# A change to a kernel

A Trainium2 kernel in raw Bass. Each change is traced through the code before it is run; then its result is given, and at the end why.

## The inputs

From the reference program:

~~~python
kernel_name = 'mk_gps_d1_gnn_r8_8e0326'
~~~

The reference program's inputs, by name, type and shape:

~~~text
x: float32 [384, 1024]
src: int32 [6528]
dst: int32 [6528]
edge_type_5: int32 [6528]
L0_gnn_edge_type_weights: float32 [4]
L0_gnn_wq: float32 [1024, 1024]
L0_gnn_bq: float32 [1024]
L0_gnn_wk: float32 [1024, 1024]
L0_gnn_bk: float32 [1024]
L0_gnn_wv: float32 [1024, 1024]
L0_gnn_bv: float32 [1024]
L0_gnn_wiq: float32 [1024, 1024]
L0_gnn_biq: float32 [1024]
L0_gnn_wik: float32 [1024, 1024]
L0_gnn_bik: float32 [1024]
L0_gnn_wiv: float32 [1024, 1024]
L0_gnn_biv: float32 [1024]
L0_gnn_wo: float32 [1024, 1024]
L0_gnn_bo: float32 [1024]
L0_mix_Wqkv: float32 [1024, 3072]
L0_mix_W1: float32 [64, 64]
L0_mix_b1: float32 [64]
L0_mix_W2: float32 [64, 1]
L0_mix_b2: float32 [1]
L0_mix_Wout: float32 [1024, 1024]
L0_mix_bout: float32 [1024]
L0_ffn_q_node_w: float32 [15, 1024]
L0_ffn_q_node_b: float32 [15]
L0_ffn_q_w1: float32 [16, 1024, 64]
L0_ffn_q_b1: float32 [16, 64]
L0_ffn_q_w2: float32 [16, 64, 1024]
L0_ffn_q_b2: float32 [16, 1024]
L0_ffn_k_node_w: float32 [15, 1024]
L0_ffn_k_node_b: float32 [15]
L0_ffn_k_w1: float32 [16, 1024, 64]
L0_ffn_k_b1: float32 [16, 64]
L0_ffn_k_w2: float32 [16, 64, 1024]
L0_ffn_k_b2: float32 [16, 1024]
L0_ffn_v_node_w: float32 [15, 1024]
L0_ffn_v_node_b: float32 [15]
L0_ffn_v_w1: float32 [16, 1024, 64]
L0_ffn_v_b1: float32 [16, 64]
L0_ffn_v_w2: float32 [16, 64, 1024]
L0_ffn_v_b2: float32 [16, 1024]
~~~

## The kernel

This version passes the check below. Parts that the changes do not touch are left out, as marked.

~~~python
from contextlib import ExitStack
import concourse.bass as bass
from concourse import mybir
F32 = mybir.dt.float32
F32R = mybir.dt.float32r
BF16 = mybir.dt.bfloat16
I32 = mybir.dt.int32
ALU = mybir.AluOpType
ACT = mybir.ActivationFunctionType
AX_X = mybir.AxisListType.X
P = 128
N = 384
D = 1024
NT = N // P
KT = D // P
MB = 256
GROUPS = D // MB
# ... lines 18 to 20 left out
ET = E // P
LEAVES = 16
# ... lines 23 to 25 left out
FFN_SCALE = D ** -0.5
# ... lines 27 to 30 left out
U_OUT = U_GNN + 3 * GROUPS
# ... lines 32 to 70 left out
        self.eng, self.sem, self.n, self.it, self.per = eng, sem, 0, None, 0
# ... lines 72 to 74 left out
        assert self.n - self.base == self.per, (self.n - self.base, self.per)
        self.n, self.it = self.base + self.per * turns, None
    def done(self, ins):
        self.n += 1
        ins.then_inc(self.sem, 1)
        self.eng.wait_ge(self.sem, self.n if self.it is None else self.it * self.per + self.n)
def fill_of(n):
    late = n.base >= U_FFN
    return Index(2 * n.base + PRE + (LN_FILLS - 2 * GROUPS if late else 0), n.it, 2 * n.step)
OUT_FILL0 = fill_of(Index(U_SORT)).value()
# ... lines 85 to 90 stand in the diff
    return Index(T_MIX0 + 14 * g.base + k, g.it, 14 * g.step)
T_GNN0 = 14 * GROUPS
def t_gnn(g, h, t):
    return Index(T_GNN0 + 14 * g.base + 3 * h + t + h // 2)
def t_inv(g, pair):
    return Index(T_GNN0 + 14 * g.base + 7 * pair + 6)
T_FFN0 = T_GNN0 + 14 * GROUPS
def hi_turn(f):
    r = f - T_GNN0
    return f if r < 0 else f - 2 * (r // 14) - (r % 14 > 6)
# ... lines 101 to 106 left out
def pv_gnn(g, h):
    return Index(PV_GNN0 + 4 * g.base + h, g.it, 4 * g.step)
PV_NODE = PV_GNN0 + 4 * GROUPS
PV_SEL = PV_NODE + 2
def s_of(kind, g, h, t):
    return Index((0 if kind == "mix" else 12 * GROUPS) + 12 * g.base + 3 * h + t, g.it, 12 * g.step)
S_FFN0 = 24 * GROUPS
def o_turn(o):
    b = o.base
    return b - PV_GNN0 + 4 * GROUPS + 1 if b >= PV_GNN0 else 4 * (b // 6) + b % 6 - 1
# ... lines 117 to 123 stand in the diff
        def region(name, kib, *layouts):
            made = []
            for layout in layouts:
                with ExitStack() as s:
                    made.append([s.enter_context(nc.sbuf_tensor(n, sh, dt)) for n, sh, dt in layout])
            sb(name, [P, int(kib * 256)], F32)
            return made
        def sem(name):
            return ctx.enter_context(nc.semaphore(name))
        ident = sb("ident", [P, P], F32)
# ... lines 134 to 139 left out
        (w4_hi,), (_, act_hi), (_, w1_raw, w1_hi, w1_lo, row_e), (_, mask01), (_, mask0, diag), \
            (_, oTm_hi, oTg_hi, y_acc, node_raw, node_hi, node_lo, neg_leaf, nsel, h_tmp, dec, lev1, lev2, lev3, sel,
             counts, before, rowf, starts, groupf, ones_b, tri_b), \
            (_, h_hi), (_, raw2, xg2), (vf_hi, _, pTf_hi, _, qf_hi, kf_hi, hT_hi, hT_lo), (_, pf_ring) = region(
# ... lines 144 to 150 left out
                [("hi_to_x2", [P, to_x], F32), ("oTm_hi", act3, F32R), ("oTg_hi", act3, F32R), ("y_acc", [P, NT, D], F32),
                 ("node_raw", [P, KT, 48], F32), ("node_hi", [P, KT, 48], F32R), ("node_lo", [P, KT, 48], F32R),
                 ("neg_leaf", [P, D], BF16), ("nsel", [P, N], BF16), ("h_tmp", [P, N], F32),
                 ("dec", [P, NT, 3, LEAVES], F32), ("lev1", [P, NT * 3, 2], F32), ("lev2", [P, NT * 3, 4], F32),
                 ("lev3", [P, NT * 3, 8], F32), ("sel", [P, NT * 3, LEAVES], F32),
# ... lines 156 to 159 left out
                [("hi_to_k2", [P, to_k], F32), ("raw2", [P, KT * MB], F32), ("xg2", [P, D], F32)],
                [("vf_hi", [P, NT, D], F32R), ("rest_of_slots01", [P, slots01 + pad - NT * D], F32), ("pTf_hi", [P, NT, N], F32R),
# ... lines 162 to 164 left out
        (w4_lo,), (_, act_lo), (_, hid, w2bd, eidx, ew), (_, mask2, rinv), \
            (_, ecol_i, ecol, ekey, edup, etmp, tri, junk), (_, oTm_lo, oTg_lo, bo_b, bout_b), (_, h_lo), (_, raw3, xg3), \
            (vf_lo, _, pTf_lo, _, qf_lo, kf_lo, xg01, selT, sel_g) = region(
# ... lines 168 to 175 left out
                [("lo_to_x2", [P, to_x], F32), ("oTm_lo", act3, F32R), ("oTg_lo", act3, F32R), ("bo_b", [P, D], F32),
                 ("bout_b", [P, D], F32)],
                [("lo_to_k", [P, to_k], F32), ("h_lo", act3, F32R)],
                [("lo_to_k2", [P, to_k], F32), ("raw3", [P, KT * MB], F32), ("xg3", [P, D], F32)],
                [("vf_lo", [P, NT, D], F32R), ("rest_of_slots01_lo", [P, slots01 + pad - NT * D], F32), ("pTf_lo", [P, NT, N], F32R),
                 ("rest_of_x_lo", [P, (KT - NT) * N], F32), ("qf_lo", act3, F32R), ("kf_lo", act3, F32R),
                 ("xg01", [P, 2, D], F32), ("selT", [P, ROWS], F32R), ("sel_g", [P, PAIRS, LEAVES], F32)])
# ... lines 183 to 188 left out
        (q_st, q_lo, k_st, v_st), (x1, b2_st, b1_st, b_raw) = region(
# ... lines 190 to 192 left out
                [("x1", [P, NT, D], F32), ("b2_st", [P, D], F32R), ("b1_st", [P, D], F32R), ("b_raw", [LEAVES, D], F32)])
        b1_by_group = b1_st[:, :].rearrange("p (g m) -> p g m", m=MB)
        top, low16 = slice(0, LEAVES), slice(32, 32 + LEAVES)
        v_hi, v_lo = v_st[:, :, :, 0, :], v_st[:, :, :, 1, :]
        (nat,), (o_acc,), (y_ring,), (out_sb,) = region(
            "region_nat", 12, [("nat", [P, NT, D], F32)], [("o_acc", act3, F32)],
            [("y_ring", [P, NT, D], F32)],
            [("out_sb", [P, NT, D], F32)])
        (x_sb,), (p_ring, pT_hi, pT_lo), (xT_hi, xT_lo, h_nat), (y_ring2,) = region(
            "region_x", 18, [("x_sb", [P, NT, D], F32)],
            [("p_ring", [P, PR, N], F32), ("pT_hi", [P, NT, N], F32R), ("pT_lo", [P, NT, N], F32R)],
            [("xT_hi", [P, 2, KT, P], F32R), ("xT_lo", [P, 2, KT, P], F32R), ("h_nat", [P, 2, MB], F32)],
            [("y_ring2", [P, NT, D], F32)])
        y_at = [(y_ring, y_ring2)[i // PAIRS][:, i % NT, :] for i in range(2 * PAIRS)]
# ... lines 207 to 254 left out
        leaf_ready = sem("leaf_ready")
        selT_ready, bias_zeroed, nsel_ready = sem("selT_ready"), sem("bias_zeroed"), sem("nsel_ready")
        b_hi_ready, b_ready, b1_masked = sem("b_hi_ready"), sem("b_ready"), sem("b1_masked")
        route_set, counts_ready, counted, rows_ready = sem("route_set"), sem("counts_ready"), sem("counted"), sem("rows_ready")
        rows_filled, rows_out = sem("rows_filled"), sem("rows_out")
        xg_in, sel_in = [sem(f"xg_in{s}") for s in range(4)], sem("sel_in")
        xT_full, xT_hi_ready, xT_ready = sem("xT_full"), sem("xT_hi_ready"), sem("xT_ready")
        st_full, st_done = sem("st_full"), sem("st_done")
        h_full, h_ready = sem("h_full"), sem("h_ready")
        hT_full, hT_hi_ready, hT_ready = sem("hT_full"), sem("hT_hi_ready"), sem("hT_ready")
# ... lines 265 to 270 stand in the diff
        block = ctx.enter_context(nc.Block())
        def flat(a):
            return a.rearrange("p a b -> p (a b)")
        def next_bias(col, s, it):
            return Index(col + 2, it, 4) if s == 0 else Index(col + 4, it, C_ZERO - (col + 4))
        @block.sync
        def _(sp):
            for t in range(NT):
                sp.dma_start(x_sb[:, t, :], x[t * P:(t + 1) * P, :]).then_inc(x_in[t], 16)
            for s in range(2):
                sp.dma_start(raw[:, s, :], wstream[s]).then_inc(raw_in[s], 16)
            for n in range(2, UNITS):
                if FILL_AT <= n < FILL_AT + 2 * NT:
                    f, part = divmod(n - FILL_AT, NT)
                    sp.dma_start(xs[f][part * MB:(part + 1) * MB, :], x[0:MB, :]).then_inc(rows_filled, 16)
                elif FILL_AT + 2 * NT <= n < FILL_AT + 2 * NT + 4:
                    f, half = divmod(n - FILL_AT - 2 * NT, 2)
                    sp.dma_start(xsel[f][half * N:(half + 1) * N, :], x[:, 0:LEAVES]).then_inc(rows_filled, 16)
                if U_DEEP + 2 <= n < U_DEEP + 4:
                    sp.wait_ge(g_full, OUT_FILL0)
                elif n >= U_DEEP + 4:
                    sp.wait_ge(w_lo_ready, lo_turn(n - 4) + 1)
                elif n - 2 in ON_POOL:
                    sp.wait_ge(w_lo_pool, lo_turn(n - 2) + 1)
# ... lines 295 to 302 stand in the diff
        @block.gpsimd
        def _(pool):
            own = Steps(pool, pool_step)
            def split_lo(n):
                pool.wait_ge(w_hi_ready, n + 1)
                nc.gpsimd.tensor_tensor(flat(w_lo[n % 2][:, :, :]), raw[:, n % 2, :], flat(w_hi[n % 2][:, :, :]),
                                        ALU.subtract).then_inc(w_lo_pool, 1)
            own.done(nc.gpsimd.memset(ident[:, :], 0.0))
            nc.gpsimd.affine_select(out=ident[:, :], in_=ident[:, :], compare_op=ALU.not_equal, fill=1.0, base=0,
                                    pattern=[[-1, P]], channel_multiplier=1).then_inc(consts_ready, 1)
            nc.gpsimd.memset(w1_raw[:, :], 0.0)
            own.done(nc.gpsimd.memset(w2bd[:, :, :], 0.0))
            for a in range(2):
                r = slice(a * DH, (a + 1) * DH)
                pool.dma_start(w1_raw[r, DH:2 * DH], w1m).then_inc(w1_in, 16)
                for m in range(2):
                    pool.dma_start(w2bd[r, m, 2 * m + a:2 * m + a + 1], w2m).then_inc(w1_in, 16)
# ... lines 320 to 335 left out
            pool.dma_start(table.rearrange("(t p m) a -> p t (m a)", t=NT, p=P), mask0[:, :, :]) \
# ... lines 337 to 354 left out
            for e in range(ET):
                nc.gpsimd.indirect_dma_start(table, bass.IndirectOffsetOnAxis(ap=eidx[:, e:e + 1], axis=0),
                                             ew[:, e:e + 1], None, bounds_check=N * N - 1, oob_is_err=False) \
# ... lines 358 to 360 left out
            for t in range(NT):
                pool.dma_start(mask8[t], table[t * P * N:(t + 1) * P * N, :].rearrange("(p m) a -> p (m a)", p=P)) \
                    .then_inc(table_in, 16)
            def split_mix(c):
                both = slice(2 * c, 2 * c + 2)
                own.done(nc.gpsimd.tensor_copy(oTm_hi[:, both, :], o_acc[:, both, :]))
                nc.gpsimd.tensor_tensor(oTm_lo[:, both, :], o_acc[:, both, :], oTm_hi[:, both, :],
                                        ALU.subtract).then_inc(split_done, 1)
            def split_gnn(gi):
                pool.wait_ge(t_free, t_inv(Index(gi), 1).value(1, 3))
                both = slice(2 * gi, 2 * gi + 2)
# ... lines 372 to 378 left out
                nc.gpsimd.tensor_tensor(oTg_lo[:, both, :], o_acc[:, both, :], oTg_hi[:, both, :], ALU.subtract) \
# ... lines 380 to 392 left out
            pool.dma_start(bo_b[:, :], bo.partition_broadcast(P)).then_inc(resid_in, 16)
            pool.dma_start(bout_b[:, :], bout.partition_broadcast(P)).then_inc(resid_in, 16)
# ... lines 395 to 400 left out
            pool.dma_start(node_raw[:, :, :], nodes).then_inc(node_in, 16)
            pool.wait_ge(o_free, pv_gnn(Index(GROUPS - 1), HG - 1).value(1, 2))
            pool.dma_start(b_raw[:, :], leaf_b[0]).then_inc(b_in, 16)
# ... lines 404 to 409 left out
            own.done(nc.gpsimd.affine_select(out=neg_leaf[:, :], in_=neg_leaf[:, :], compare_op=ALU.is_ge, fill=0.0,
                                             base=0, pattern=[[1, D]], channel_multiplier=-DH))
            nc.gpsimd.affine_select(out=neg_leaf[:, :], in_=neg_leaf[:, :], compare_op=ALU.is_ge, fill=0.0,
                                    base=DH - 1, pattern=[[-1, D]], channel_multiplier=DH).then_inc(leaf_ready, 1)
# ... lines 414 to 420 left out
            def bias_rows(k):
                pool.wait_ge(b_ready, k)
                pool.dma_start(b_raw[:, :], leaf_b[k]).then_inc(b_in, 16)
            def mask_b1(k):
                pool.wait_ge(b_in, 16 * (k + 1))
                own.done(nc.gpsimd.affine_select(out=b_raw[:, :], in_=b_raw[:, :], compare_op=ALU.is_ge, fill=-BIG,
                                                 base=0, pattern=[[1, D]], channel_multiplier=-DH))
                nc.gpsimd.affine_select(out=b_raw[:, :], in_=b_raw[:, :], compare_op=ALU.is_ge, fill=-BIG,
                                        base=DH - 1, pattern=[[-1, D]], channel_multiplier=DH).then_inc(b1_masked, 1)
            def rows_of(f, t):
                return bass.IndirectOffsetOnAxis(ap=row_of[:, NT * t + f:NT * t + f + 1], axis=0)
            def load_pair(i):
                f, p = divmod(i, PAIRS)
                if i >= 4:
                    pool.wait_ge(xT_full, 2 * (i - 3))
                elif i >= 2:
                    pool.wait_ge(g_full, OUT_FILL0)
                pool.dma_start(xg[i % 4], xs[f][p * P:(p + 1) * P, :]).then_inc(xg_in[i % 4], 16)
            def load_sel(f):
                if f:
                    pool.wait_ge(st_full, 2 * f)
                pool.dma_start(sel_g[:, :, :], xsel[f].rearrange("(s p) l -> p s l", p=P)).then_inc(sel_in, 16)
            def store_pair(i):
                f, p = divmod(i, PAIRS)
                pool.wait_ge(y_act, i + 1)
# ... lines 446 to 458 stand in the diff
            def sort_rows(f):
                for t in range(NT):
                    nc.gpsimd.indirect_dma_start(xs[f], rows_of(f + 1, t), nat[:, t, :], None,
                                                 bounds_check=ROWS - 1, oob_is_err=False).then_inc(rows_out, 16)
                    nc.gpsimd.indirect_dma_start(xsel[f], rows_of(f + 1, t), sel[:, NT * t + f + 1, :], None,
                                                 bounds_check=ROWS - 1, oob_is_err=False).then_inc(rows_out, 16)
                pool.wait_ge(rows_out, 16 * 2 * NT * (f + 1))
            sort_rows(0)
            load_sel(0)
# ... lines 468 to 477 left out
                    mask_b1(3)
                    load_sel(1)
            for i in range(PAIRS):
                if i < 2:
                    load_pair(PAIRS + 2 + i)
                store_pair(i)
                if i == 2:
                    bias_rows(4)
                    load_pair(PAIRS + 4)
# ... lines 487 to 495 stand in the diff
            act.dma_start(pp[:, :], pp_in).then_inc(small_in, 16)
            act.dma_start(ecol_i[:, :, :], ecols).then_inc(small_in, 16)
            def split_hi(n):
                s, to = raw_slot(n.base), w_slot(n.base)
                act.wait_ge(raw_in[s], 16 * raw_turn(n.base))
                if n.it is None and U_OUT + 6 <= n.base <= U_FFN:
                    act.wait_ge(wo_full, WO_END[n.base - U_OUT - 6])
                elif n.it is None and n.base >= U_SORT:
                    f, u = divmod(n.base - U_SORT - GROUPS, 2 * GROUPS)
                    if f < 0:
                        act.wait_ge(g_full, fill_of(n + -3).value())
                    elif u < GROUPS:
                        act.wait_ge(h_full, PAIRS * f + u + NT)
                    else:
                        act.wait_ge(y_full, 2 * (PAIRS * f + u - GROUPS + NT))
                elif not (n.it is None and n.base < 2):
                    act.wait_ge(g_full, fill_of(n + -1).value())
                nc.scalar.activation(flat(w_hi[to][:, :, :]), raws[s], ACT.Copy).then_inc(w_hi_ready, 1)
            def take_T(n, hi, tile, bias, func=ACT.Identity, tiles=(0, 1), banks=g_bank):
                for m in tiles:
# ... lines 516 to 519 left out
                    if bias is None:
                        ins = nc.scalar.activation(dst, src, ACT.Copy)
# ... lines 522 to 524 left out
            low, high = slice(0, DH), slice(DH, P)
            def take_K(n, m, col):
                act.wait_ge(g_full, (fill_of(n) + m).value(1, 1))
                for a, r in enumerate((low, high)):
                    if col is None:
                        ins = nc.scalar.activation(k_st[r, m, a, :], g_bank[m][r, 0:N], ACT.Copy)
# ... lines 531 to 534 left out
            def take_Q(n, m, col):
                act.wait_ge(g_full, (fill_of(n) + m).value(1, 1))
                for to_own in (True, False):
                    for a, r in enumerate((low, high)):
                        to = r if to_own else (high, low)[a]
                        if col is None:
                            ins = nc.scalar.activation(q_st[to, m, a, :], g_bank[m][r, 0:N], ACT.Copy)
# ... lines 542 to 545 left out
            def take_V(n, half):
                act.wait_ge(g_full, (fill_of(n) + half).value(1, 1))
                t0, nt = (0, 2) if half == 0 else (2, 1)
                nc.scalar.activation(v_hi[:, t0:t0 + nt],
                                     g_bank[half][:, 0:nt * MB].rearrange("p (t h d) -> p t h d", h=HG, d=DH),
                                     ACT.Copy).then_inc(g_hi, 1)
            def take_norm(fill0, t, halves=(0, 1)):
                for j in halves:
                    act.wait_ge(g_full, fill0 + 2 * t + j + 1)
                    nc.scalar.activation(act_hi[:, 4 * j:4 * j + 4, t * P:(t + 1) * P],
                                         ln_bank[fill0 > 0][t][j][:, :].rearrange("p (k n) -> p k n", n=P),
                                         ACT.Copy).then_inc(g_hi, 1)
# ... lines 558 to 581 left out
            def take_pT(tile_of, tiles=range(NT)):
                for t in tiles:
                    f = tile_of(t)
                    act.wait_ge(t_full, f.value(1, 1))
                    nc.scalar.activation(pT_hi[:, :, t * P:(t + 1) * P],
                                         t_bank[f.slot(2)][:, 0:N].rearrange("p (m n) -> p m n", n=P),
                                         ACT.Copy).then_inc(t_hi, 1)
            def take_o(g, h, o):
                act.wait_ge(o_full, o.value(1, 1))
                to, far = ((low, high), (high, low))[h % 2]
                nc.scalar.activation(o_acc[to, 2 * g.base + h // 2, :], o_bank[far, 0:N], ACT.Copy).then_inc(o_half, 1)
# ... lines 593 to 605 left out
            def take_alpha(g):
                act.wait_ge(t_full, t_mix(g, 1).value(1, 1))
                nc.scalar.activation(alpha, t_bank[1][:, 0:NT * HG], ACT.Copy).then_inc(t_hi, 1)
# ... lines 609 to 623 left out
            nc.scalar.activation(w1_hi[:, :], w1_raw[:, :], ACT.Copy).then_inc(w1_ready, 1)
# ... lines 625 to 659 left out
            for gi in range(GROUPS):
# ... lines 661 to 673 left out
                for h in range(HG):
                    def take(m):
                        if more and h == 2:
                            take_K(n + 3, m, None)
                        elif more:
                            take_chain(u + (0, 1, None, 2)[h], m)
                        elif h < 2:
                            take_chain(u + h, m)
                        elif h == 2:
                            take_K(n + 3, m, C_BIK)
                        elif m == 0:
# ... lines 685 to 754 left out
            nc.scalar.activation(flat(node_hi[:, :, :]), flat(node_raw[:, :, :]), ACT.Copy).then_inc(node_hi_ready, 1)
# ... lines 756 to 769 left out
            nc.scalar.activation(h_tmp[0:48, :], s_bank[0][0:48, 0:N], ACT.Copy).then_inc(o_free, 1)
# ... lines 771 to 774 left out
            def leaf_bias(k, to):
# ... lines 776 to 778 left out
                nc.scalar.activation(to[top, :], b_raw[:, :], ACT.Copy).then_inc(b_hi_ready, 1)
# ... lines 780 to 785 left out
            for r in (top, low16):
                nc.scalar.activation(selT[r, 0:N], o_bank[top, 0:N], ACT.Copy).then_inc(selT_ready, 1)
            def take_pair(i):
                if i >= 2:
                    act.wait_ge(h_full, i - 1)
                for j in range(2):
                    act.wait_ge(xT_full, 2 * i + j + 1)
                    nc.scalar.activation(xT_hi[:, i % 2, 4 * j:4 * j + 4, :],
                                         t_bank[j][:, :].rearrange("p (k n) -> p k n", n=P),
                                         ACT.Copy).then_inc(xT_hi_ready, 1)
            def take_sel(f, part):
                act.wait_ge(st_full, 2 * f + part + 1)
                for r in (top, low16):
                    last = nc.scalar.activation(selT[r, part * N:(part + 1) * N], o_bank[top, 0:N], ACT.Copy)
                last.then_inc(st_done, 1)
            def take_h(i):
                if i >= 2:
                    act.wait_ge(hT_full, i - 1)
                act.wait_ge(h_full, i + 1)
                nc.scalar.activation(h_nat[:, i % 2, :], g_bank[i % 2][:, 0:MB], ACT.Relu).then_inc(h_ready, 1)
            def take_hT(i):
                act.wait_ge(hT_full, i + 1)
# ... lines 808 to 814 stand in the diff
            def take_kT(c):
                t, j = divmod(c, 2)
                if c == 0:
                    act.wait_ge(w_lo_ready, lo_turn(U_SECOND[2] + 1) + 1)
                act.wait_ge(kT_full, c + 1)
                nc.scalar.activation(kf_hi[:, 4 * j:4 * j + 4, t * P:(t + 1) * P],
                                     t_bank[c % 2][:, :].rearrange("p (k n) -> p k n", n=P),
                                     ACT.Copy).then_inc(kT_hi_ready, 1)
            for u in range(GROUPS):
# ... lines 824 to 832 left out
            for f in range(2):
                i0, n0 = PAIRS * f, U_FIRST[f + 1]
                for p in range(PAIRS):
# ... lines 836 to 841 left out
                    elif p == 0:
                        split_hi(Index(n0 + 3))
                    elif p >= NT:
# ... lines 845 to 849 left out
                    if p == 2:
                        if f == 0:
                            act.wait_ge(g_full, OUT_FILL0)
                        else:
                            act.wait_ge(y_full, 2 * PAIRS)
                        leaf_bias(2 + 2 * f, b2_st)
                    take_h(i0 + p)
                for p in range(PAIRS):
# ... lines 858 to 864 left out
                    if f:
                        take_kT(p)
                    elif p in (2, 4):
                        take_pair(PAIRS + p // 4)
                    if (f, p) == (0, 2):
                        act.wait_ge(h_full, PAIRS)
                        leaf_bias(3, b1_st)
            def last_exp(t):
                q = S_FFN0 + t
# ... lines 874 to 893 stand in the diff
        @block.vector
        def _(dve):
            own = Steps(dve, dve_step)
            V = nc.vector
            for c, (s, k) in enumerate(((g_free, 2), (e_done, 3), (t_free, 2), (o_free, 1))):
                V.memset(small[:, 153 + c:154 + c], 0.0).then_inc(s, k)
            def split_lo(n):
                to = w_slot(n.base)
                dve.wait_ge(w_hi_ready, n.value(1, 1))
                V.tensor_tensor(flat(w_lo[to][:, :, :]), raws[raw_slot(n.base)], flat(w_hi[to][:, :, :]), ALU.subtract) \
                 .then_inc(w_lo_ready, 1)
            low, high = slice(0, DH), slice(DH, P)
# ... lines 906 to 908 left out
            def take_T(n, hi, lo, tile, bias, tiles=(0, 1)):
                for m in tiles:
# ... lines 911 to 915 left out
                    if bias is None:
                        ins = V.tensor_tensor(l2, src, h2, ALU.subtract)
                    else:
                        ins = V.scalar_tensor_tensor(l2, src, pp[:, bass.ds((bias + m).value(), 1)], h2,
                                                     ALU.add, ALU.subtract)
                    ins.then_inc(g_free, 1)
            def take_V(n, half):
                g_hi_wait(fill_of(n) + half)
                t0, nt = (0, 2) if half == 0 else (2, 1)
                V.tensor_tensor(v_lo[:, t0:t0 + nt],
                                g_bank[half][:, 0:nt * MB].rearrange("p (t h d) -> p t h d", h=HG, d=DH),
                                v_hi[:, t0:t0 + nt], ALU.subtract).then_inc(g_free, 1)
            def take_K(n, m, col):
                g_hi_wait(fill_of(n) + m)
                for a, (r, other) in enumerate(((low, high), (high, low))):
                    if col is None:
                        ins = V.tensor_tensor(k_st[other, m, a, :], g_bank[m][r, 0:N], k_st[r, m, a, :], ALU.subtract)
                    else:
                        ins = V.scalar_tensor_tensor(k_st[other, m, a, :], g_bank[m][r, 0:N],
                                                     pp[r, col + m:col + m + 1], k_st[r, m, a, :],
                                                     ALU.add, ALU.subtract)
                ins.then_inc(g_free, 1)
            def take_Q(n, m, col):
                g_hi_wait(fill_of(n) + m)
                for a, r in enumerate((low, high)):
                    if col is None:
                        ins = V.tensor_tensor(q_lo[r, m, a, :], g_bank[m][r, 0:N], q_st[r, m, a, :], ALU.subtract)
                    else:
                        ins = V.scalar_tensor_tensor(q_lo[r, m, a, :], g_bank[m][r, 0:N], pp[r, col + m:col + m + 1],
                                                     q_st[r, m, a, :], ALU.add, ALU.subtract)
# ... lines 946 to 951 left out
            def norm(src, n, t, chunks):
# ... lines 953 to 956 left out
                col = slice(t, t + 1)
# ... lines 958 to 965 left out
            def take_norm(fill0, t):
                for j in range(2):
                    g_hi_wait(Index(fill0 + 2 * t + j))
                    at = act_lo[:, 4 * j:4 * j + 4, t * P:(t + 1) * P]
                    V.tensor_tensor(at, ln_bank[fill0 > 0][t][j][:, :].rearrange("p (k n) -> p k n", n=P),
                                    act_hi[:, 4 * j:4 * j + 4, t * P:(t + 1) * P], ALU.subtract).then_inc(g_free, 1)
# ... lines 972 to 1008 left out
            def take_pT(tile_of, tiles=range(NT)):
                for t in tiles:
                    f = tile_of(t)
                    dve.wait_ge(t_hi, hi_turn(f.base) + 1)
                    cols = slice(t * P, (t + 1) * P)
                    V.tensor_tensor(pT_lo[:, :, cols], t_bank[f.slot(2)][:, 0:N].rearrange("p (m n) -> p m n", n=P),
                                    pT_hi[:, :, cols], ALU.subtract).then_inc(t_free, 1)
# ... lines 1016 to 1043 left out
            def add_out(n, half):
                cols = slice((n.base - U_OUT) * MB, (n.base - U_OUT + 1) * MB)
                dve.wait_ge(g_full, (fill_of(n) + half).value(1, 1))
                t0, nt = (0, 2) if half == 0 else (2, 1)
                at = y_acc[:, t0:t0 + nt, cols]
                V.tensor_tensor(at, at, g_bank[half][:, 0:nt * MB].rearrange("p (t m) -> p t m", m=MB),
# ... lines 1050 to 1071 left out
            V.tensor_tensor(w1_lo[:, :], w1_raw[:, :], w1_hi[:, :], ALU.subtract).then_inc(w1_ready, 1)
# ... lines 1073 to 1095 left out
            for gi in range(GROUPS):
# ... lines 1097 to 1112 left out
                for h in range(HG):
                    def take(m):
                        if more and h == 2:
                            take_K(n + 3, m, None)
                        elif more:
                            take_chain(u + (0, 1, None, 2)[h], m)
                        elif h < 2:
                            take_chain(u + h, m)
                        elif h == 2:
                            take_K(n + 3, m, C_BIK)
                        elif m == 0:
# ... lines 1124 to 1207 left out
            def add_wo(c, t):
                dve.wait_ge(wo_full, ((2, 3, 4), (5, 6, 8))[c][t])
                cols = slice(c * 512, (c + 1) * 512)
                own.done(V.tensor_tensor(x1[:, t, cols], y_acc[:, t, cols], wo_bank[c][t][:, :], ALU.add))
# ... lines 1212 to 1222 left out
            V.tensor_tensor(flat(node_lo[:, :, :]), flat(node_raw[:, :, :]), flat(node_hi[:, :, :]), ALU.subtract) \
# ... lines 1224 to 1255 left out
            for a in range(1, 4):
# ... lines 1257 to 1259 left out
                last = V.tensor_tensor(pair[:, :, :, 0], level[a - 1][:, :, :], pair[:, :, :, 1], ALU.subtract)
# ... lines 1261 to 1263 left out
            def first_linear(f, n, tile, banks=g_bank):
                if banks is g_bank:
                    split_lo(n + 1)
                for m in range(2):
# ... lines 1268 to 1274 left out
                    V.tensor_tensor(l2, h_tmp[:, :], h2, ALU.subtract).then_inc(g_free, 1)
            def leaf_bias(k, to):
                dve.wait_ge(b_hi_ready, k + 1)
                V.tensor_tensor(to[low16, :], b_raw[:, :], to[top, :], ALU.subtract).then_inc(b_ready, 1)
# ... lines 1279 to 1308 left out
            V.tensor_scalar(nsel[0:LEAVES, :], o_bank[0:LEAVES, 0:N], -1.0, 1.0, ALU.mult, ALU.add) \
# ... lines 1310 to 1315 left out
            def take_pair(i):
                for j in range(2):
                    dve.wait_ge(xT_hi_ready, 2 * i + j + 1)
                    at = slice(4 * j, 4 * j + 4)
                    V.tensor_tensor(xT_lo[:, i % 2, at, :], t_bank[j][:, :].rearrange("p (k n) -> p k n", n=P),
                                    xT_hi[:, i % 2, at, :], ALU.subtract).then_inc(xT_ready, 1)
            def take_hT(i):
                dve.wait_ge(hT_hi_ready, i + 1)
                p = i % PAIRS
# ... lines 1325 to 1331 stand in the diff
            def take_kT(c):
                t, j = divmod(c, 2)
                dve.wait_ge(kT_hi_ready, c + 1)
                at, cols = slice(4 * j, 4 * j + 4), slice(t * P, (t + 1) * P)
                V.tensor_tensor(kf_lo[:, at, cols], t_bank[c % 2][:, :].rearrange("p (k n) -> p k n", n=P),
                                kf_hi[:, at, cols], ALU.subtract).then_inc(kT_ready, 1)
            for u in range(GROUPS):
                n = Index(U_SECOND[0] + u)
                split_lo(n + 1)
# ... lines 1341 to 1347 left out
            for f in range(2):
                i0, n0 = PAIRS * f, U_FIRST[f + 1]
                for p in range(PAIRS):
# ... lines 1351 to 1354 left out
                    elif p == 0:
                        split_lo(Index(n0 + 3))
                    elif p >= NT:
# ... lines 1358 to 1362 left out
                for p in range(PAIRS):
# ... lines 1364 to 1369 left out
                    elif p in (2, 4):
                        take_pair(PAIRS + p // 4)
                    take_y(i0 + p)
                    if p == 0:
                        take_hT(i0 + PAIRS - 1)
                    if (f, p) == (0, 2):
                        leaf_bias(3, b1_st)
            def last_max(t):
                q = S_FFN0 + t
                dve.wait_ge(s_full, q + 1)
# ... lines 1380 to 1388 stand in the diff
                V.tensor_tensor(pTf_lo[:, :, at], t_bank[t % 2][:, 0:N].rearrange("p (m n) -> p m n", n=P),
# ... lines 1390 to 1407 stand in the diff
        def _(pe):
            mm = nc.tensor.matmul
            def product(out, pairs):
                todo = [(a[i], b[j]) for a, b in pairs for i, j in ((0, 0), (0, 1), (1, 0))]
                for c, (a, b) in enumerate(todo):
                    last = mm(out, a, b, start=c == 0, stop=c == len(todo) - 1)
                return last
            def unit_ready(n):
                if n.it is None and n.base in ON_POOL:
# ... lines 1417 to 1421 left out
            def gemm_T(n, src_hi, src_lo, k0=0, tiles=(0, 1), after=None, halfway=None, at_end=None,
                       between=None, hi_first=False, free=None):
                s = w_slot(n.base)
                for m in tiles:
# ... lines 1426 to 1428 left out
                    elif m == 0:
                        unit_ready(n)
                    pe.wait_ge(g_free, LN_FILLS - 4 + 2 if m == 0 and hi_first else free or f.value(1, 1))
                    out, c = g_bank[m][:, 0:N], slice(m * P, (m + 1) * P)
# ... lines 1433 to 1464 left out
            def gemm_N(n, src_hi, src_lo, k0, half, between=None):
                s = n.slot(2)
                if half == 0:
                    unit_ready(n)
                pe.wait_ge(g_free, (fill_of(n) + half).value(1, 1))
                for t in ((0, 1), (2,))[half]:
                    out = g_bank[half][:, (t % 2) * MB:(t % 2) * MB + MB]
                    c = slice(t * P, (t + 1) * P)
# ... lines 1473 to 1490 left out
            def head_scores(kind, g, h):
                m, a = h // 2, h % 2
                for t in range(NT):
# ... lines 1494 to 1498 left out
                    c = slice(t * P, (t + 1) * P)
# ... lines 1500 to 1514 left out
            def head_out(h, last_tile, o):
# ... lines 1516 to 1518 left out
                for c, (m, p) in enumerate(todo):
# ... lines 1520 to 1540 left out
            def hidden_layer(g, m):
                pe.wait_ge(o_free, pv_hid(g, m).value(1, 1))
                todo = [(w, a) for a in range(2) for w in (w1_hi, w1_lo)]
                for c, (w, a) in enumerate(todo):
# ... lines 1545 to 1655 left out
            for gi in range(GROUPS):
# ... lines 1657 to 1728 left out
                else:
                    pe.wait_ge(split_done, GROUPS)
                    for half in range(2):
                        gemm_N(n + 1, oTm_hi, oTm_lo, 0, half, between=in_W0)
                    for half in range(2):
                        gemm_N(n + 2, oTm_hi, oTm_lo, 0, half, between=in_W1)
# ... lines 1735 to 1742 left out
            for u in (2, 3):
                for half in range(2):
                    gemm_N(Index(U_OUT + u), oTm_hi, oTm_lo, 0, half, between=in_W2 if u == 2 else None)
# ... lines 1746 to 1761 left out
            def first_part(m, w, x, cols, start=False):
                for k in range(KT):
                    mm(t_bank[m][:, cols], w[0][:, k, m * P:(m + 1) * P], x[:, k, cols], start=start and k == 0,
                       stop=False)
            def wo_tile(c, kh, t, between=None):
# ... lines 1767 to 1772 left out
                ct = slice(t * P, (t + 1) * P)
# ... lines 1774 to 1802 left out
            early, late = slice(0, 2 * P), slice(2 * P, N)
            pe.wait_ge(node_ready, 1)
            pe.wait_ge(g_free, ln_fill + 2 + 2)
            node_scores(slice(0, P), False)
# ... lines 1807 to 1812 left out
            node_scores(slice(P, 2 * P), False)
# ... lines 1814 to 1817 left out
            node_scores(slice(2 * P, N), True)
            unit_ready(Index(U_FFN))
            for m in range(2):
                first_part(m, w0_hi, act_lo, slice(0, N))
                if m == 0:
                    node_tiles()
                first_part(m, w0_lo, act_hi, slice(0, N))
            def leaf_tiles():
                pe.wait_ge(sel_ready, 1)
                pe.wait_ge(o_free, PV_SEL + 1)
                for t in range(NT):
                    last = nc.tensor.transpose(o_bank[0:LEAVES, t * P:(t + 1) * P], sel[:, 3 * t, :], ident[:, :])
                last.then_inc(o_full, 1)
            def count():
                pe.wait_ge(counts_ready, 1)
                for t in range(NT):
                    out = s_bank[2][:, 12 * t:12 * t + 12]
                    todo = [(ones_b, 1, j) for j in range(NT)] + [(ones_b, 0, j) for j in range(t)] + [(tri_b, 0, t)]
                    for c, (a, which, j) in enumerate(todo):
# ... lines 1837 to 1842 left out
            for u in range(1, GROUPS):
                n = Index(U_FFN + u)
                def leaf_mask(m, out, u=u):
                    if u == 0 and m == 0:
                        pe.wait_ge(nsel_ready, 1)
                    cols = slice(u * MB + m * P, u * MB + (m + 1) * P)
                    return mm(out, neg_leaf[:, cols], nsel[:, :], start=False, stop=True)
                def in_first(m, k):
# ... lines 1851 to 1853 left out
                    if (u, m, k) == (1, 1, 1):
                        count()
# ... lines 1856 to 1878 left out
            _, group = nc.values_load_multi_w_load_instructions(
                group_of[0:1, 0:2 * PAIRS], engines=(mybir.EngineType.PE,), min_val=0, max_val=GROUPS - 1,
                skip_runtime_bounds_check_because="a count of three comparisons")
# ... lines 1882 to 1885 left out
            def sel_T(f, part):
# ... lines 1887 to 1891 left out
                for c in range(NT):
                    last = nc.tensor.transpose(o_bank[0:LEAVES, c * P:(c + 1) * P], sel_g[:, NT * part + c, :], ident[:, :])
# ... lines 1894 to 1903 left out
            def back_T(c):
                t, j = divmod(c, 2)
                pe.wait_ge(back_in[t], 16)
# ... lines 1907 to 1910 left out
                for q in range(4):
                    k = 4 * j + q
                    last = nc.tensor.transpose(t_bank[c % 2][:, q * P:(q + 1) * P], y_ring[:, t, k * P:(k + 1) * P],
                                               ident[:, :])
                last.then_inc(kT_full, 1)
            def first_pair(i, between):
                f, p = divmod(i, PAIRS)
# ... lines 1918 to 1937 left out
            def second_pair(i, between):
                f, p = divmod(i, PAIRS)
# ... lines 1940 to 1942 left out
                for half in range(2):
                    j = 2 * p + half
                    if j >= 3:
                        pe.wait_ge((y_act, y_dve)[(j - 3) % 2], PAIRS * f + (j - 3) // 2 + 1)
                    elif f:
                        pe.wait_ge(y_act, PAIRS)
                        pe.wait_ge(y_dve, PAIRS)
                    out = s_bank[j % 3][:, :]
                    for c in range(2):
                        hi, lo = (w_at(a, i, 4, 2 * c + half) for a in (w4_hi_half, w4_lo_half))
# ... lines 1953 to 1957 left out
                    mm(out, selT[:, p * P:(p + 1) * P], b2_st[:, half * 512:(half + 1) * 512],
                       start=False, stop=True).then_inc(y_full, 1)
                    between(half)
            for f in range(2):
# ... lines 1962 to 1971 left out
                for p in range(PAIRS):
                    def in_pair(half):
                        if (p, half) == (0, 1):
                            hidden_T(i0 + PAIRS - 1)
                        if f == 0 and half == 0 and p in (2, 4):
                            pair_T(PAIRS + p // 4)
                        if f and half == 0:
                            back_T(p)
                    second_pair(i0 + p, in_pair)
            def last_scores(t, between=None):
                q = S_FFN0 + t
                c = slice(t * P, (t + 1) * P)
                if t == 0:
                    pe.wait_ge(kT_ready, K_FILLS)
                pe.wait_ge((y_dve, y_act, y_dve)[t], 2 * PAIRS - (t == 0))
# ... lines 1987 to 1993 left out
            def last_T(t):
                pe.wait_ge(p_ready, 12 * GROUPS + t + 1)
                pe.wait_ge(t_free, T_FFN0 + t + 1)
                if t < 2:
                    pe.wait_ge(kT_ready, K_FILLS)
                for m in range(NT):
                    last = nc.tensor.transpose(t_bank[t % 2][:, m * P:(m + 1) * P],
                                               pf_ring[:, t, m * P:(m + 1) * P], ident[:, :])
                last.then_inc(t_full, 1)
            def in_scores(k):
                if k == 5:
                    last_T(0)
            last_scores(0)
# ... lines 2007 to 2023 stand in the diff
                                              for m in range(NT)]).then_inc(g_full, 1)
def kernel(**inputs):
    import numpy as np
    import concourse.bacc as bacc
    from concourse.bass_utils import run_bass_kernel_spmd
    def arr(name):
        return np.asarray(inputs[name])
    def units(w):
        return np.ascontiguousarray(w.reshape(KT, P, GROUPS, MB).transpose(2, 1, 0, 3)).reshape(GROUPS, P, KT * MB)
    def halves(w):
# ... lines 2034 to 2041 left out
    mq, mk, mv_ = (units(wqkv[:, i * D:(i + 1) * D]) for i in range(3))
    def leaf_rows(w):
        return np.ascontiguousarray(w.reshape(GROUPS, 2, P, D).transpose(0, 2, 1, 3)).reshape(GROUPS, P, KT * MB)
    first = {f: units(arr(f"L0_ffn_{f}_w1").transpose(1, 0, 2).reshape(D, D)) for f in "qkv"}
    second = {f: (units if f == "q" else leaf_rows)(arr(f"L0_ffn_{f}_w2").reshape(D, D)) for f in "qkv"}
# ... lines 2047 to 2051 left out
    for u, w in enumerate(list(t["wq"]) + list(t["wk"]) + list(t["wv"])):
# ... lines 2053 to 2058 left out
    wstream = np.stack(stream)
    assert wstream.shape == (UNITS, P, KT * MB)
    def wide(v):
        return np.broadcast_to(v.reshape(1, -1), (P, v.size))
    node_b = np.zeros((3, LEAVES), np.float32)
    nodes = np.zeros((3, LEAVES, D), np.float32)
    for i, f in enumerate("qkv"):
        node_b[i, :LEAVES - 1] = arr(f"L0_ffn_{f}_node_b")
        nodes[i, :LEAVES - 1] = arr(f"L0_ffn_{f}_node_w")
# ... lines 2068 to 2073 left out
    assert pp.shape == (P, PP)
    ecols = np.stack([arr(n).reshape(ET, P).T for n in ("src", "dst", "edge_type_5")], axis=1)
    def blocks(b):
        made = np.zeros((LEAVES, LEAVES, DH), np.float32)
        made[np.arange(LEAVES), np.arange(LEAVES)] = b
        return made.reshape(LEAVES, D)
    leaf_b = [arr("L0_ffn_q_b2")]
    for f in "kv":
        leaf_b += [blocks(arr(f"L0_ffn_{f}_b1")), arr(f"L0_ffn_{f}_b2")]
    arrays = {
        "x": arr("x"),
        "wstream": wstream,
        "ecols": ecols,
        "pp_in": pp,
        "w1m": arr("L0_mix_W1"),
        "w2m": arr("L0_mix_W2"),
        "bo": arr("L0_gnn_bo"),
        "bout": arr("L0_mix_bout"),
        "nodes": nodes.reshape(3 * LEAVES, KT, P).transpose(2, 1, 0),
        "leaf_b": np.stack(leaf_b),
    }
    nc = bacc.Bacc("TRN2", target_bir_lowering=False, num_devices=1)
    args = {}
    for name, a in arrays.items():
# ... lines 2098 to 2105 stand in the diff
    return r.results[0]["out_dram"]
~~~

## The check

Each version is built for the chip and then run in the instruction-level simulator with its race detector on. The run must end, and the outputs must be finite and agree with the reference within bounds. A version can fail by a data race, a semaphore race, a deadlock, NaN or inf, wrong values, a read of memory that it has not written, or a refusal by the build. The simulator fills memory that was never written with NaN and refuses most reads of bytes that still belong to an earlier tile.

## Change 1, to the kernel above

~~~diff
--- before.py
+++ after.py
@@ -85,6 +85,8 @@
 PAIRS = NT + GROUPS - 1
 ROWS = PAIRS * P
 K_FILLS = 2 * NT
+V_PAIRS = 1 * PAIRS
+LAST = ((0, 0), (1, 0), (0, 1), (1, 1), (2, 0), (2, 1))
 FILL_AT, FILLINGS = U_K0 + 8, 2 * NT + 4
 T_MIX0 = 0
 def t_mix(g, k):
@@ -117,7 +119,7 @@
 KEY_TILES = (ET + 3) // 4
 PR = 6
 TTR_START = 3.0e38
-def program(nc, x, wstream, ecols, pp_in, table, w1m, w2m, bo, bout, nodes, leaf_b, xs, xsel, ys, out):
+def program(nc, x, wstream, ecols, pp_in, table, w1m, w2m, bo, bout, nodes, leaf_b, xs, xsel, ys, yv, out):
     with ExitStack() as ctx:
         def sb(name, shape, dt):
             return ctx.enter_context(nc.sbuf_tensor(name, shape, dt))
@@ -265,6 +267,8 @@
         y_full, y_act, y_dve = sem("y_full"), sem("y_act"), sem("y_dve")
         y_out, back_in = [sem(f"y_out{i}") for i in range(NT)], [sem(f"back_in{t}") for t in range(NT)]
         kT_full, kT_hi_ready, kT_ready = sem("kT_full"), sem("kT_hi_ready"), sem("kT_ready")
+        v_out = [[sem(f"v_out{h}{i}") for i in range(NT)] for h in range(2)]
+        v_in = [[sem(f"v_in{h}{t}") for t in range(NT)] for h in range(2)]
         vf_hi_ready, vf_ready = sem("vf_hi_ready"), sem("vf_ready")
         out_ready, out_done = sem("out_ready"), sem("out_done")
         dve_step, act_step, pool_step = sem("dve_step"), sem("act_step"), sem("pool_step")
@@ -295,8 +299,8 @@
                 else:
                     sp.wait_ge(w_lo_ready, lo_turn(n - 2) + 1)
                 sp.dma_start(raws[raw_slot(n)], wstream[n]).then_inc(raw_in[raw_slot(n)], 16)
-            for i in range(2 * NT):
-                t, cols = i // 2, slice(i % 2 * 512, i % 2 * 512 + 512)
+            for i, (t, half) in enumerate(LAST):
+                cols = slice(half * 512, half * 512 + 512)
                 sp.wait_ge(out_ready, i + 1)
                 sp.dma_start(out[t * P:(t + 1) * P, cols], out_sb[:, t, cols]).then_inc(out_done, 16)
             sp.wait_ge(out_done, 16 * 2 * NT)
@@ -446,13 +450,25 @@
                 pool.wait_ge(y_dve, i + 1)
                 pool.dma_start(ys[f][p * P:(p + 1) * P, :], y_at[i]).then_inc(y_out[i % NT], 16)
             def bring_back(f):
-                if f:
-                    pool.wait_ge(kT_full, K_FILLS)
                 for s in y_out:
                     pool.wait_ge(s, 16 * (PAIRS // NT) * (f + 1))
                 for t in range(NT):
                     nc.gpsimd.indirect_dma_start(y_ring[:, t, :], None, ys[f], rows_of(f + 1, t),
                                                  bounds_check=ROWS - 1, oob_is_err=False).then_inc(back_in[t], 16)
+            def store_v(i, half):
+                p = i - V_PAIRS
+                pool.wait_ge((y_act, y_dve)[half], i + 1)
+                pool.dma_start(yv[half][p * P:(p + 1) * P, :], y_at[i][:, half * 512:(half + 1) * 512]) \
+                    .then_inc(v_out[half][p % NT], 16)
+            def bring_v(half):
+                if half == 0:
+                    pool.wait_ge(kT_full, K_FILLS)
+                for s in v_out[half]:
+                    pool.wait_ge(s, 16 * (PAIRS // NT))
+                for t in range(NT):
+                    nc.gpsimd.indirect_dma_start(y_ring[:, t, half * 512:(half + 1) * 512], None, yv[half],
+                                                 rows_of(2, t), bounds_check=ROWS - 1,
+                                                 oob_is_err=False).then_inc(v_in[half][t], 16)
             pool.wait_ge(rows_ready, 1)
             pool.wait_ge(ln_a, 2 * NT)
             pool.wait_ge(rows_filled, 16 * FILLINGS)
@@ -487,9 +503,11 @@
                 if i == 4:
                     load_pair(PAIRS + 5)
             bring_back(0)
-            for i in range(PAIRS, 2 * PAIRS):
-                store_pair(i)
-            bring_back(1)
+            for i in range(V_PAIRS, V_PAIRS + PAIRS):
+                for half in range(2):
+                    store_v(i, half)
+            for half in range(2):
+                bring_v(half)
         @block.scalar
         def _(act):
             own = Steps(act, act_step)
@@ -808,7 +826,9 @@
                 nc.scalar.activation(hT_hi[:, i % PAIRS, :, :], o_bank[:, 0:MB].rearrange("p (c n) -> p c n", n=P),
                                      ACT.Copy).then_inc(hT_hi_ready, 1)
             def take_y(i):
-                if i >= NT:
+                if i >= V_PAIRS + NT:
+                    act.wait_ge(v_out[0][i % NT], 16)
+                elif i >= NT:
                     act.wait_ge(y_out[i % NT], 16 * (i // NT))
                 act.wait_ge(y_full, 2 * i + 1)
                 nc.scalar.activation(y_at[i][:, 0:512], s_bank[2 * i % 3][:, :], ACT.Copy).then_inc(y_act, 1)
@@ -874,20 +894,24 @@
                 act.wait_ge(e_in, q + 1)
                 nc.scalar.activation(pf_ring[:, t, :], s_bank[q % 3][:, 0:N], ACT.Exp, bias=nbias[:, t:t + 1],
                                      scale=FFN_SCALE, accum_out=esum[:, t:t + 1]).then_inc(e_done, 1)
-            def take_v(t):
-                act.wait_ge(back_in[t], 32)
-                nc.scalar.activation(vf_hi[:, t, :], y_ring[:, t, :], ACT.Copy).then_inc(vf_hi_ready, 1)
+            def take_v(half, t):
+                cols = slice(half * 512, (half + 1) * 512)
+                act.wait_ge(v_in[half][t], 16)
+                nc.scalar.activation(vf_hi[:, t, cols], y_ring[:, t, cols], ACT.Copy).then_inc(vf_hi_ready, 1)
             def take_last(t):
                 act.wait_ge(t_full, T_FFN0 + t + 1)
                 nc.scalar.activation(pTf_hi[:, :, t * P:(t + 1) * P],
                                      t_bank[t % 2][:, 0:N].rearrange("p (m n) -> p m n", n=P),
                                      ACT.Copy).then_inc(t_hi, 1)
             last_exp(0)
+            act.wait_ge(y_full, 2 * (V_PAIRS + PAIRS))
+            for t in range(NT):
+                take_v(0, t)
             last_exp(1)
-            take_v(0)
+            take_v(1, 0)
+            take_v(1, 1)
             take_last(0)
-            take_v(1)
-            take_v(2)
+            take_v(1, 2)
             last_exp(2)
             take_last(1)
             take_last(2)
@@ -1325,7 +1349,9 @@
                 V.tensor_tensor(hT_lo[:, p, :, :], o_bank[:, 0:MB].rearrange("p (c n) -> p c n", n=P), hT_hi[:, p, :, :],
                                 ALU.subtract).then_inc(hT_ready, 1)
             def take_y(i):
-                if i >= NT:
+                if i >= V_PAIRS + NT:
+                    dve.wait_ge(v_out[1][i % NT], 16)
+                elif i >= NT:
                     dve.wait_ge(y_out[i % NT], 16 * (i // NT))
                 dve.wait_ge(y_full, 2 * i + 2)
                 V.tensor_copy(y_at[i][:, 512:1024], s_bank[(2 * i + 1) % 3][:, :]).then_inc(y_dve, 1)
@@ -1380,9 +1406,11 @@
                 own.done(V.reduce_max(nbias[:, t:t + 1], s_bank[q % 3][:, 0:N], AX_X))
                 V.tensor_scalar(nbias[:, t:t + 1], nbias[:, t:t + 1], -FFN_SCALE, None, ALU.mult) \
                  .then_inc(e_in, 1)
-            def take_v(t):
-                dve.wait_ge(vf_hi_ready, t + 1)
-                V.tensor_tensor(vf_lo[:, t, :], y_ring[:, t, :], vf_hi[:, t, :], ALU.subtract).then_inc(vf_ready, 1)
+            def take_v(half, t):
+                cols = slice(half * 512, (half + 1) * 512)
+                dve.wait_ge(vf_hi_ready, NT * half + t + 1)
+                V.tensor_tensor(vf_lo[:, t, cols], y_ring[:, t, cols], vf_hi[:, t, cols], ALU.subtract) \
+                 .then_inc(vf_ready, 1)
             def take_last(t):
                 dve.wait_ge(t_hi, hi_turn(T_FFN0 + t) + 1)
                 at = slice(t * P, (t + 1) * P)
@@ -1390,18 +1418,21 @@
                                 pTf_hi[:, :, at], ALU.subtract).then_inc(t_free, 1)
             last_max(0)
             normalise(pf_ring, Index(S_FFN0), 0)
+            for t in range(NT):
+                take_v(0, t)
             last_max(1)
             normalise(pf_ring, Index(S_FFN0 + 1), 1)
-            take_v(0)
+            take_v(1, 0)
+            take_v(1, 1)
             take_last(0)
-            take_v(1)
             last_max(2)
-            take_v(2)
+            take_v(1, 2)
             normalise(pf_ring, Index(S_FFN0 + 2), 2)
             take_last(1)
-            take_last(2)
-            for i in range(2 * NT):
-                t, cols = i // 2, slice(i % 2 * 512, i % 2 * 512 + 512)
+            for i, (t, half) in enumerate(LAST):
+                cols = slice(half * 512, half * 512 + 512)
+                if i == 1:
+                    take_last(2)
                 dve.wait_ge(g_full, OUT_FILL0 + i + 1)
                 V.tensor_tensor(out_sb[:, t, cols], g_bank[i % 2][:, :], x1[:, t, cols], ALU.add).then_inc(out_ready, 1)
         @block.tensor
@@ -2007,17 +2038,18 @@
             last_scores(1)
             last_scores(2, in_scores)
             last_T(1)
-            for i in range(2 * NT):
-                t, half = divmod(i, 2)
+            for i, (t, half) in enumerate(LAST):
                 c, cols = slice(t * P, (t + 1) * P), slice(half * 512, (half + 1) * 512)
                 if i == 0:
                     pe.wait_ge(h_ready, 2 * PAIRS)
                     pe.wait_ge(vf_ready, NT)
+                if i == 2:
+                    pe.wait_ge(vf_ready, 2 * NT)
                 if half == 0:
                     pe.wait_ge(t_free, T_FFN0 + t + 3)
                 if i >= 2:
                     pe.wait_ge(out_ready, i - 1)
-                if i == 1:
+                if i == 2:
                     last_T(2)
                 product(g_bank[i % 2][:, :], [((pTf_hi[:, m, c], pTf_lo[:, m, c]),
                                                (vf_hi[:, m, cols], vf_lo[:, m, cols]))
@@ -2098,8 +2130,9 @@
         arrays[name] = a = np.ascontiguousarray(a)
         args[name] = nc.dram_tensor(f"{name}_dram", a.shape, mybir.dt.from_np(a.dtype), kind="ExternalInput").ap()
     args["table"] = nc.dram_tensor("edge_table", (N * N, 1), F32).ap()
-    for name, shape in (("xs", (ROWS, D)), ("xsel", (ROWS, LEAVES)), ("ys", (ROWS, D))):
-        args[name] = [nc.dram_tensor(f"{name}{f}", shape, F32).ap() for f in range(2)]
+    for name, count, shape in (("xs", 2, (ROWS, D)), ("xsel", 2, (ROWS, LEAVES)), ("ys", 1, (ROWS, D)),
+                               ("yv", 2, (ROWS, 512))):
+        args[name] = [nc.dram_tensor(f"{name}{f}", shape, F32).ap() for f in range(count)]
     args["out"] = nc.dram_tensor("out_dram", (N, D), F32, kind="ExternalOutput").ap()
     program(nc, **args)
     r = run_bass_kernel_spmd(nc, [{f"{k}_dram": a for k, a in arrays.items()}], core_ids=[0])
~~~

### Trace

1. The hunks in order.
 - Constants: `V_PAIRS = 1 * PAIRS`, and `LAST`, six (t, half) pairs.
 - `program` gains the argument `yv`.
 - Twelve semaphores: `v_out[h][i]` and `v_in[h][t]`.
 - SP stores the output in `LAST` order.
 - Pool: `bring_back` loses its `kT_full` wait; `store_v` and `bring_v` are new; pairs 6..11 go by half rows through `yv`.
 - ACT and DVE `take_y`: pairs from 9 on wait on `v_out`.
 - ACT tail: `take_v(half, t)`, a new wait on `y_full`, new order.
 - DVE tail: the same split, and `take_last(2)` moves into the output loop.
 - PE tail: `LAST` order, a second `vf_ready` wait, `last_T(2)` at i = 2.
 - Host: one `ys`, two `yv` of (ROWS, 512).

2. Constants: NT = 3, GROUPS = 4, so PAIRS = 6, ROWS = 768, K_FILLS = 6, V_PAIRS = 6. `LAST` holds every one of the six (t, half) pairs once. SP, DVE and PE all enumerate it, so `out_ready` i+1 names the same tile on each side. SP reads `out_sb[:, t, cols]`, exactly what DVE wrote for that i.

3. Does anything still index `ys[1]`? The printed uses are `store_pair`, whose calls are now only i = 0..5 (f = 0), and `bring_back(0)`. The host makes a list of one. `yv[half]` is a list of two. The names `yv0` and `yv1` do not meet the other names.

4. Stores of the v pairs. `y_at[6..11]` are slots 0,1,2,0,1,2 of `y_ring2`. ACT writes columns 0:512 and increments `y_act`; DVE writes 512:1024 and increments `y_dve`. `store_v(i, half)` waits for `(y_act, y_dve)[half]` at i+1 and reads only that half. First: i = 6, p = 0, rows 0:128, `v_out[0][0]` to 16. Middle: i = 9, p = 3, `v_out[0][0]` to 32. Last: i = 11, p = 5, rows 640:768, `v_out[.][2]` to 32. All 768 rows of both tensors get written.

5. Can a slot be overwritten while its store is reading it? ACT `take_y(9)` waits `v_out[0][0]` ≥ 16, the store of pair 6's low half, and writes only that half. DVE waits `v_out[1][0]` for its own half. Pairs 10 and 11 use slots 1 and 2 likewise. Pairs 6, 7, 8 still wait `y_out[i % NT]` ≥ 32, which the stores of pairs 3, 4, 5 supply. Each wait has its producer.

6. The Trainium skill's DMA page warns that two DMAs in flight sharing a semaphore can fill each other's count. Store 9 on `v_out[0][0]` is issued only after `y_act` ≥ 10, which ACT gives only after seeing 16 from store 6. The high half has the same chain through `y_dve`. The two are never in flight together, so neither 16 nor 32 is ambiguous. The halves have separate semaphores.

7. `bring_v`. It writes `y_ring`, which `back_T(0..5)` reads. `pool.wait_ge(kT_full, K_FILLS)` at half 0 orders all six transposes first, and half 1 follows on the same issuer. The f = 0 stores out of `y_ring` were awaited by `bring_back(0)`, and its gathers by PE's `back_in[t]` wait ahead of `kT_full`. On the DRAM side, `v_out[half][0..2]` ≥ 32 means all six stores of that half landed. The row index is `rows_of(2, t)`, what `rows_of(f + 1, t)` was for f = 1. The source has 512 elements per row and the destination is 512 wide, so the row scale agrees. The bound ROWS-1 suits `yv`.

8. Is `vf_hi` written while weights are still read? `vf_hi`, 3072 words, lies over weight slots 0 and 1, which `second_pair` may use through `w4_hi`. `v_in[0]` proves `y_act` 12, and also `y_dve` 12, since Pool passes that wait in `store_v(11, 1)` before `bring_v(0)`; `y_dve` 12 needs `y_full` 24, so the high half of pair 11 is no longer reading weights. ACT also has `act.wait_ge(y_full, 2 * (V_PAIRS + PAIRS))` = 24 before `take_v(0, 0)`. Twelve pairs times two halves is 24, so the last matmul has completed. `vf_lo` follows, since DVE waits on `vf_hi_ready`. This hazard is closed, and that line repeats what `v_in[0]` already proves.

9. Counts of `vf_hi_ready`. ACT order is (0,0), (0,1), (0,2), (1,0), (1,1), (1,2), giving 1..6. DVE waits NT*half + t + 1: 1, 2, 3, 4, 5, 6 in the same order. `vf_ready` = 3 means the low columns hi and lo for all t; 6 means everything. PE i = 0 and 1 read half 0 after 3; i = 2 reads half 1 after 6, and i = 3, 4, 5 follow it.

10. Does the tail deadlock?
 - PE issues scores 0, 1, 2 with `last_T(0)` inside the third, then `last_T(1)`. The three score banks are distinct, and the printed waits are `kT_ready`, `y_dve`, `y_act`. Lines 1987-1993 are left out.
 - ACT exp(0) needs DVE max(0), which precedes DVE's `take_v(0, .)`. ACT's `take_v(0, .)` needs Pool, which needs only `kT_full`, the y semaphores and its stores.
 - DVE max(1) does not need ACT's exp(1). ACT exp(1) then feeds normalise(1), and ACT takes (1,0), (1,1).
 - ACT `take_last(0)` needs `last_T(0)`, which needs normalise(0), already issued on DVE. ACT (1,2) comes before exp(2), and DVE max(2) comes before its (1,2); neither blocks the other.
 - normalise(2) follows exp(2); `take_last(1)` follows `last_T(1)`.

11. The output loop, where PE and DVE now interleave. After `take_last(1)`, `t_free` is T_FFN0+4.
 - PE i = 0 needs +3 and `vf_ready` 3: runs. PE i = 1, (1,0), needs +4: runs in `g_bank[1]`.
 - DVE i = 0 sees OUT_FILL0+1 and sets `out_ready` 1. DVE i = 1 enters `take_last(2)` and waits for `t_hi`.
 - PE i = 2 needs `vf_ready` 6 and `out_ready` 1, both there. `last_T(2)` needs p_ready for tile 2 and `t_free` +3, both there. ACT, then DVE, drain it, giving +5.
 - DVE proceeds to OUT_FILL0+2. PE i = 4, (2,0), waits for +5, now available; i = 5 waits `out_ready` 4. No cycle.

12. PSUM in that loop. `g_bank[0]` is rewritten at i = 2 after `out_ready` 1, `g_bank[1]` at i = 3 after 2, and so on. The first use of both is behind `h_ready` 12, ACT's last read of them. `last_T(2)` fills `t_bank[0]`, last drained by `take_last(0)`, covered by +3. PE touches that bank again nowhere. No collision of bank and quadrant is left unordered.

13. `out_sb` and `y_ring` have the same region and layout. Before DVE's first output add, DVE has waited `vf_hi_ready` 6, so all ACT reads of `y_ring` are complete. Its own reads are earlier on a strict FIFO; the fill waited for at i = 2, the first high-half tile, follows `vf_ready` 6, and at i = 0 the slice's own reads are covered by `vf_ready` 3. The gathers landed before ACT's `v_in` waits.

14. Operands. `take_v` on DVE has two SBUF inputs, both from partition 0, so the different-quadrant hang does not arise. GpSimd gains only DMAs. `yv` is DRAM, so SBUF use does not grow. Twelve more semaphores against the 256 on the core, of which some are reserved: the total is not fully printed, but the visible declarations are below that.

15. Forecast. No fault was found. The riskiest new access is `vf_hi` over the weight slots, and Pool's `y_dve` 12 wait ahead of `bring_v(0)` already closes it. Next is `take_last(2)` between the output adds, which closes because DVE's i = 0 add precedes it. The remaining risk lies in left-out lines. The version is expected to pass.

Verdict before the run: it passes the check (chance of passing: 90 in 100).

### Result

The version passed the check. It also gave the right result on a Trainium2 chip.

## Why change 1 passed

A near version deadlocked:

~~~text
DeadlockException: Deadlock detected!
simulate(): machine quiescent with 13 timeline(s) still parked — deadlock:
  Core 0: ACT waits for PE, PE waits for DVE, DVE waits for ACT.
  Core 0: ACT is stuck at I-1971 (Activation, kernel.py:903): t_full (Sem127) is 114 and must be >= 115. PE I-10186 (Matmult, kernel.py:2030) would add 1, but comes 3 instructions after I-10183, where PE is stuck.
  Core 0: PE is stuck at I-10183 (EventSemaphore, just before kernel.py:2030): out_ready (Sem205) is 0 and must be >= 1. DVE I-3651 (TensorTensor, kernel.py:1436) would add 1, but comes 1 instruction after I-3649, where DVE is stuck; 5 more instructions would add to it.
[cut]
~~~

From that version to this one:

~~~diff
--- before.py
+++ after.py
@@ -1430,7 +1430,8 @@
             normalise(pf_ring, Index(S_FFN0 + 2), 2)
             take_last(1)
-            take_last(2)
             for i, (t, half) in enumerate(LAST):
                 cols = slice(half * 512, half * 512 + 512)
+                if i == 1:
+                    take_last(2)
                 dve.wait_ge(g_full, OUT_FILL0 + i + 1)
                 V.tensor_tensor(out_sb[:, t, cols], g_bank[i % 2][:, :], x1[:, t, cols], ALU.add).then_inc(out_ready, 1)
~~~

The tail holds a three-engine loop that one misplaced call would close. PE now issues `last_T(2)` at `i == 2`, after `if i >= 2: pe.wait_ge(out_ready, i - 1)`, so the last transpose needs `out_ready` 1. DVE gives that only after its i = 0 add. ACT's `take_last(2)` waits for `t_full` at T_FFN0 + 3 = 115, and DVE's `take_last(2)` waits for ACT through `t_hi`.

With `if i == 1: take_last(2)`, the first add comes before the call. It needs only `g_full` at OUT_FILL0 + 1, from a product whose inputs are ready. `out_ready` becomes 1, PE passes its wait and transposes, ACT and DVE drain, and `t_free` reaches T_FFN0 + 5 before (2, 0) at i = 4 asks for it.

The near version calls `take_last(2)` before the loop. Its message shows the loop: ACT at `t_full` 114 needing 115, PE stopped at `out_ready` 0 needing 1, three instructions before the matmult that would add to `t_full`, and DVE stopped one instruction before the add.

In the kernel before the change `take_last(2)` also stood ahead of the loop. There `last_T(2)` came at `i == 1`, before any `out_ready` wait. The deciding rule comes from the code: each engine meets its waits in program order.

The trace in hindsight. The forecast was right. Step 11 decided it: PE's i = 2 has `out_ready` 1 from DVE's i = 0 add, which precedes `take_last(2)`, so `t_free` reaches +5 for i = 4. Recounted, T_FFN0 is 112, so the third transpose brings `t_full` to 115, as the near version's message says. Step 15 ranked the `vf_hi` overwrite above this order; the near run shows how easily the order breaks, and no run removed the `y_full` 24 wait (not run). Step 8 rests partly on left-out slot layouts, step 10 on left-out lines in `last_scores`, step 14 on an unprinted semaphore total. The simulator pass settles those for the check, and the chip gave the right result.

To carry over. When a transpose is moved behind a wait on the consumer's output count, check that the consumer produces that count before it waits for the transpose's result, following every engine in between.
